# A change to a kernel

A Trainium2 kernel in raw Bass. Each change is traced through the code before it is run; then its result is given, and at the end why.

## The inputs

From the reference program:

~~~python
kernel_name = 'mk_rec_standalone_d1_rec_r8_06926e'
_drawn_inputs = setup_inputs
def setup_inputs(seed: int=0):
    np.random.seed(seed)
    _w = jnp.asarray
    def _rec_inputs():
        import jax
        import jax.numpy as jnp
        _rk = jax.random.key(seed)
        r_inputs = -0.000292821 + 1.00034 * jax.random.normal(jax.random.fold_in(_rk, 1), (1024, 32, 64), jnp.float32)
        return r_inputs
    r_inputs = _rec_inputs()
    def _L0_rec_setup():
        import jax, jax.numpy as jnp
        import numpy as np
        B, F_SIZE, DIM = (256, 32, 64)
        LAYER_SIZES = (128, 128)
        def _cin_forward(inputs, Ws, bs):
            batch, _, dim = inputs.shape
            x0 = inputs
            h = inputs
            finals = []
            n_layers = len(Ws)
            for i in range(n_layers):
                H = h.shape[1]
                M = x0.shape[1]
                z = jnp.einsum('bhd,bmd->bhmd', h, x0).reshape(batch, H * M, dim)
                out = jnp.einsum('bcd,oc->bod', z, Ws[i]) + bs[i][None, :, None]
                out = jax.nn.relu(out)
                size = Ws[i].shape[0]
                if i != n_layers - 1:
                    h = out[:, :size // 2, :]
                    finals.append(out[:, size // 2:, :])
                else:
                    finals.append(out)
            result = jnp.concatenate(finals, axis=1)
            return jnp.sum(result, axis=-1)
        key = jax.random.key(seed)
        k1, k2, k3 = jax.random.split(key, 3)
        inputs = jax.random.normal(k1, (B, F_SIZE, DIM), dtype=jnp.float32)
        W0 = jax.random.normal(k2, (128, F_SIZE * F_SIZE), dtype=jnp.float32) * 0.03
        b0 = jnp.zeros((128,), dtype=jnp.float32)
        W1 = jax.random.normal(k3, (128, 64 * F_SIZE), dtype=jnp.float32) * 0.03
        b1 = jnp.zeros((128,), dtype=jnp.float32)
        return {'inputs': inputs, 'W0': W0, 'b0': b0, 'W1': W1, 'b1': b1}
    _L0_rec_all = _L0_rec_setup()
    _L0_rec_in = {k: v for k, v in _L0_rec_all.items() if k in ('W0', 'b0', 'W1', 'b1')}
    del _L0_rec_all
    return {'r_inputs': r_inputs, 'L0_rec_W0': _L0_rec_in['W0'], 'L0_rec_b0': _L0_rec_in['b0'], 'L0_rec_W1': _L0_rec_in['W1'], 'L0_rec_b1': _L0_rec_in['b1']}
def setup_inputs(seed=0):
    import zlib
    import numpy as np
    out = dict(_drawn_inputs(seed))
    spreads = {'L0_rec_b0': (0.0, 0.1), 'L0_rec_b1': (0.0, 0.1)}
    factors = {}
    for name, (base, spread) in spreads.items():
        noise = np.random.default_rng([zlib.crc32(name.encode()), seed]).standard_normal(out[name].shape)
        drawn = base * np.exp(spread * noise) if base else spread * noise
        out[name] = jnp.asarray(drawn.astype(out[name].dtype))
    for name, factor in factors.items():
        out[name] = (out[name] * factor).astype(out[name].dtype)
    return out
~~~

## The kernel

This version passes the check below.

~~~python
from contextlib import ExitStack
import concourse.bass as bass
from concourse import mybir
F32 = mybir.dt.float32
F32R = mybir.dt.float32r
ALU = mybir.AluOpType
ACT = mybir.ActivationFunctionType
AX_X = mybir.AxisListType.X
P = 128
N = 512
DIM = 64
BPC = N // DIM
BODY = 4
RING = 4
GPC = 5
LOADS = 5
def past(count, n):
    return not isinstance(count, int) or count >= n
def build(nc, xT, w0, w0swap, w1, wuv, sel, b0, b1, outT):
    S = xT.shape[1]
    CHUNKS = S // N
    BATCH = S // DIM
    assert CHUNKS % BODY == 0 and (BODY * GPC) % RING == 0
    with ExitStack() as ctx:
        def sb(name, shape, dt=F32):
            return ctx.enter_context(nc.sbuf_tensor(name, shape, dt))
        def sem(name):
            return ctx.enter_context(nc.semaphore(name))
        q = sb("q", [P, BODY, 4, N])
        a = sb("a", [P, BODY, N])
        uv = sb("uv", [P, BODY, 2, N])
        z = sb("z", [P, RING, 4, N])
        zuv = sb("zuv", [P, 2, N])
        w0_sb = sb("w0_sb", [P, 4, P])
        w0s_sb = sb("w0s_sb", [P, 4, P])
        w1_sb = sb("w1_sb", [P, 16, P])
        wuv_sb = sb("wuv_sb", [P, P])
        sel_sb = sb("sel_sb", [P, 4, P])
        selr = sb("selr", [P, 4, P], F32R)
        b0_sb = sb("b0_sb", [P, 1])
        b1_sb = sb("b1_sb", [P, 1])
        r0 = sb("r0", [P, 2, N])
        hs = sb("hs", [P, 2, N], F32R)
        r1 = sb("r1", [P, 2, N])
        sum0 = sb("sum0", [P, BATCH])
        sum1 = sb("sum1", [P, BATCH])
        p_ps = ctx.enter_context(nc.psum_tensor("p_ps", [P, 4, N], F32))
        out0 = ctx.enter_context(nc.psum_tensor("out0", [P, 2, N], F32))
        out1 = ctx.enter_context(nc.psum_tensor("out1", [P, 2, N], F32))
        weights_loaded = sem("weights_loaded")
        x_loaded = [sem(f"x_loaded{s}") for s in range(BODY)]
        w_ready = sem("w_ready")
        sel_ready = sem("sel_ready")
        z_ready = sem("z_ready")
        zuv_ready = sem("zuv_ready")
        group_done = sem("group_done")
        layer0_done = sem("layer0_done")
        r0_ready = sem("r0_ready")
        hh_ready = sem("hh_ready")
        hl_ready = sem("hl_ready")
        p_ready = sem("p_ready")
        r1_ready = sem("r1_ready")
        sum0_ready = sem("sum0_ready")
        sum1_ready = sem("sum1_ready")
        stored = sem("stored")
        block = ctx.enter_context(nc.Block())
        def x_rows(pattern, row, c):
            return bass.AP(xT.tensor, row * S + c * N, [[st * S, n] for st, n in pattern] + [[1, N]])
        def run(eng, chunk):
            for c in range(BODY):
                chunk(c, c)
            with eng.Fori(BODY, CHUNKS - BODY, BODY) as base:
                for k in range(BODY):
                    chunk(base + k, k)
            for k in range(BODY):
                chunk(CHUNKS - BODY + k, k)
        def group1(c, j):
            return c * GPC + 2 + j - (isinstance(c, int) and c == CHUNKS - 1)
        def slot1(c, k, j):
            return (k * GPC + 2 + j - (isinstance(c, int) and c == CHUNKS - 1)) % RING
        def visit(c):
            return c // BODY + 1
        @block.sync
        def _(sp):
            def load(c, k):
                if past(c, BODY):
                    sp.wait_ge(z_ready, (c - BODY) * GPC + 6)
                sp.dma_start(q[:, k], x_rows([(0, 16), (4, 8), (1, 4)], 0, c)).then_inc(x_loaded[k], 16)
                sp.dma_start(a[0:96, k], x_rows([(4, 3), (1, 4), (4, 8)], 4, c)).then_inc(x_loaded[k], 16)
                sp.dma_start(a[96:128, k], x_rows([(1, 4), (4, 8)], 44, c)).then_inc(x_loaded[k], 16)
                sp.dma_start(uv[:, k, 0], x_rows([(0, 8), (1, 16)], 0, c)).then_inc(x_loaded[k], 16)
                sp.dma_start(uv[:, k, 1], x_rows([(0, 2), (1, 64)], 76, c)).then_inc(x_loaded[k], 16)
            run(sp, load)
            sp.wait_ge(sum0_ready, CHUNKS)
            sp.wait_ge(sum1_ready, CHUNKS)
            sp.dma_start(outT[0:64, :], sum0[64:128, :]).then_inc(stored, 16)
            sp.dma_start(outT[64:192, :], sum1[:, :]).then_inc(stored, 16)
            sp.wait_ge(stored, 32)
        @block.scalar
        def _(act):
            for dst, src in ((w0_sb, w0), (w0s_sb, w0swap), (w1_sb, w1), (wuv_sb, wuv), (sel_sb, sel), (b0_sb, b0), (b1_sb, b1)):
                act.dma_start(dst[:], src).then_inc(weights_loaded, 16)
            act.wait_ge(weights_loaded, 7 * 16)
            nc.scalar.activation(selr[:], sel_sb[:], ACT.Copy).then_inc(sel_ready, 1)
            def relu0(c, k):
                act.wait_ge(layer0_done, c + 1)
                if past(c, 2):
                    act.wait_ge(sum0_ready, c - 1)
                    act.wait_ge(hl_ready, c - 1)
                    act.wait_ge(p_ready, c - 1)
                nc.scalar.activation(r0[:, k % 2], out0[:, k % 2], ACT.Relu, bias=b0_sb[:]).then_inc(r0_ready, 1)
                nc.scalar.activation(hs[0:64, k % 2], out0[0:64, k % 2], ACT.Relu, bias=b0_sb[0:64]).then_inc(hh_ready, 1)
            def relu1(c, k):
                act.wait_ge(group_done, group1(c, 3) + 1)
                if past(c, 2):
                    act.wait_ge(sum1_ready, c - 1)
                nc.scalar.activation(r1[:, k % 2], out1[:, k % 2], ACT.Relu, bias=b1_sb[:]).then_inc(r1_ready, 1)
            relu0(0, 0)
            def chunk(c, k):
                if past(c, 1):
                    relu1(c - 1, (k - 1) % BODY)
                if not (isinstance(c, int) and c + 1 >= CHUNKS):
                    relu0(c + 1, (k + 1) % BODY)
            run(act, chunk)
            relu1(CHUNKS - 1, BODY - 1)
        @block.vector
        def _(dve):
            dve.wait_ge(weights_loaded, 7 * 16)
            nc.vector.tensor_tensor(w0_sb[:], w0_sb[:], w0s_sb[:], ALU.add).then_inc(w_ready, 1)
            def products0(c, k, g, slot):
                dve.wait_ge(x_loaded[k], 16 * LOADS * visit(c))
                if past(g, RING):
                    dve.wait_ge(group_done, g - RING + 1)
                nc.vector.tensor_tensor(z[:, slot], a[:, k].unsqueeze(1).to_broadcast([P, 4, N]), q[:, k], ALU.mult).then_inc(z_ready, 1)
                if past(c, 2):
                    dve.wait_ge(layer0_done, c - 1)
                nc.vector.tensor_tensor(zuv[:, k % 2], uv[:, k, 0], uv[:, k, 1], ALU.mult).then_inc(zuv_ready, 1)
            def products1(c, k, j, g, slot):
                if j == 0:
                    dve.wait_ge(p_ready, c + 1)
                if past(g, RING):
                    dve.wait_ge(group_done, g - RING + 1)
                nc.vector.tensor_tensor(z[:, slot], p_ps[:], q[:, k, j].unsqueeze(1).to_broadcast([P, 4, N]), ALU.mult).then_inc(z_ready, 1)
            def low_h(c, k):
                dve.wait_ge(r0_ready, c + 1)
                dve.wait_ge(hh_ready, c + 1)
                nc.vector.tensor_tensor(hs[64:128, k % 2], r0[0:64, k % 2], hs[0:64, k % 2].bitcast(F32), ALU.subtract).then_inc(hl_ready, 1)
            def sums0(c, k):
                nc.vector.tensor_reduce(sum0[64:128, bass.ds(c * BPC, BPC)], r0[64:128, k % 2].rearrange("p (b d) -> p b d", d=DIM), AX_X, ALU.add).then_inc(sum0_ready, 1)
            def sums1(c, k):
                dve.wait_ge(r1_ready, c + 1)
                nc.vector.tensor_reduce(sum1[:, bass.ds(c * BPC, BPC)], r1[:, k % 2].rearrange("p (b d) -> p b d", d=DIM), AX_X, ALU.add).then_inc(sum1_ready, 1)
            products0(0, 0, 0, 0)
            products0(1, 1, 1, 1)
            low_h(0, 0)
            sums0(0, 0)
            def chunk(c, k):
                for j in range(4):
                    products1(c, k, j, group1(c, j), slot1(c, k, j))
                    if j == 2 and not (isinstance(c, int) and c + 1 >= CHUNKS):
                        low_h(c + 1, (k + 1) % BODY)
                if not (isinstance(c, int) and c + 1 >= CHUNKS):
                    sums0(c + 1, (k + 1) % BODY)
                if past(c, 1):
                    sums1(c - 1, (k - 1) % BODY)
                if not (isinstance(c, int) and c + 2 >= CHUNKS):
                    products0(c + 2, (k + 2) % BODY, c * GPC + 6, (k * GPC + 6) % RING)
            run(dve, chunk)
            sums1(CHUNKS - 1, BODY - 1)
        @block.tensor
        def _(pe):
            pe.wait_ge(w_ready, 1)
            pe.wait_ge(sel_ready, 1)
            def contract0(c, k, g, slot):
                if past(c, 2):
                    pe.wait_ge(r0_ready, c - 1)
                    pe.wait_ge(hh_ready, c - 1)
                pe.wait_ge(z_ready, g + 1)
                for j in range(4):
                    last = nc.tensor.matmul(out0[:, k % 2], w0_sb[:, j], z[:, slot, j], start=j == 0, stop=False)
                last.then_inc(group_done, 1)
                pe.wait_ge(zuv_ready, c + 1)
                nc.tensor.matmul(out0[:, k % 2], wuv_sb[0:64], zuv[0:64, k % 2], start=False, stop=True).then_inc(layer0_done, 1)
            def contract1(c, k, j, g, slot):
                if j == 0 and past(c, 2):
                    pe.wait_ge(r1_ready, c - 1)
                pe.wait_ge(z_ready, g + 1)
                for i in range(4):
                    last = nc.tensor.matmul(out1[:, k % 2], w1_sb[:, 4 * j + i], z[:, slot, i], start=j + i == 0, stop=j + i == 6)
                last.then_inc(group_done, 1)
            def select(c, k):
                pe.wait_ge(hl_ready, c + 1)
                pe.wait_ge(hh_ready, c + 1)
                if past(c, 1):
                    pe.wait_ge(z_ready, c * GPC + 1)
                for i in range(4):
                    last = nc.tensor.matmul(p_ps[:, i], selr[:, i], hs[:, k % 2], start=True, stop=True)
                last.then_inc(p_ready, 1)
            contract0(0, 0, 0, 0)
            contract0(1, 1, 1, 1)
            select(0, 0)
            def chunk(c, k):
                for j in range(4):
                    contract1(c, k, j, group1(c, j), slot1(c, k, j))
                    if j == 1 and not (isinstance(c, int) and c + 1 >= CHUNKS):
                        select(c + 1, (k + 1) % BODY)
                if not (isinstance(c, int) and c + 2 >= CHUNKS):
                    contract0(c + 2, (k + 2) % BODY, c * GPC + 6, (k * GPC + 6) % RING)
            run(pe, chunk)
def kernel(r_inputs, L0_rec_W0, L0_rec_b0, L0_rec_W1, L0_rec_b1):
    import numpy as np
    import concourse.bacc as bacc
    from concourse.bass_utils import run_bass_kernel_spmd
    x = np.asarray(r_inputs)
    B, M, D = x.shape
    xT = np.ascontiguousarray(np.transpose(x, (1, 0, 2))).reshape(M, B * D)
    f = np.arange(16)
    xT = np.concatenate([xT, xT[0:12], xT[16:32], xT[16:32]] + [xT[4 * (f // 4) + e] for e in range(4)], axis=0)
    s, i, mb = (t.reshape(-1) for t in np.meshgrid(np.arange(4), np.arange(4), np.arange(8), indexing="ij"))
    block = np.where(s < 3, (mb + s + 1) % 8, 4 + mb % 4)
    fa = 4 * block + i
    w0t = np.ascontiguousarray(np.asarray(L0_rec_W0).T)
    w0t = np.concatenate([w0t, np.zeros((1, 128), w0t.dtype)], axis=0)
    fq = 4 * mb[:, None] + np.arange(4)[None, :]
    w0 = w0t[fa[:, None] * 32 + fq]
    w0swap = w0t[np.where((block != mb)[:, None], fq * 32 + fa[:, None], 1024)]
    wuv = np.concatenate([w0t[f * 32 + 4 * (f // 4) + e] for e in range(4)], axis=0)
    wuv = np.concatenate([wuv, wuv], axis=0)
    w1 = np.asarray(L0_rec_W1).reshape(128, 16, 4, 8, 4).transpose(1, 3, 4, 2, 0).reshape(128, 16, 128)
    sel = np.zeros((128, 4, 128), np.float32)
    r = np.arange(128)
    for ii in range(4):
        sel[4 * (r // 8) + ii, ii, r] = 1
        sel[64 + 4 * (r // 8) + ii, ii, r] = 1
    arrays = {"xT": xT, "w0": w0, "w0swap": w0swap, "w1": w1, "wuv": wuv, "sel": sel,
              "b0": np.asarray(L0_rec_b0).reshape(128, 1), "b1": np.asarray(L0_rec_b1).reshape(128, 1)}
    arrays = {n: np.ascontiguousarray(v) for n, v in arrays.items()}
    nc = bacc.Bacc("TRN2", target_bir_lowering=False, num_devices=1)
    args = [nc.dram_tensor(n, v.shape, mybir.dt.from_np(v.dtype), kind="ExternalInput").ap() for n, v in arrays.items()]
    outT = nc.dram_tensor("outT", (192, B), F32, kind="ExternalOutput").ap()
    build(nc, *args, outT)
    res = run_bass_kernel_spmd(nc, [arrays], core_ids=[0])
    return np.ascontiguousarray(res.results[0]["outT"].T)
~~~

## The check

Each version is built for the chip and then run in the instruction-level simulator with its race detector on. The run must end, and the outputs must be finite and agree with the reference within bounds. A version can fail by a data race, a semaphore race, a deadlock, NaN or inf, wrong values, a read of memory that it has not written, or a refusal by the build. The simulator fills memory that was never written with NaN and refuses most reads of bytes that still belong to an earlier tile.

## Change 1, to the kernel above

~~~diff
--- before.py
+++ after.py
@@ -14,6 +14,10 @@
 RING = 4
 GPC = 5
 LOADS = 5
+BY_POOL = (4, 4, 0, 4, 0)
+BY_DVE = (0, 0, 0, 0, 2)
+SPLIT = tuple(p + d for p, d in zip(BY_POOL, BY_DVE))
+NATIVE1 = 8
 def past(count, n):
     return not isinstance(count, int) or count >= n
 def build(nc, xT, w0, w0swap, w1, wuv, sel, b0, b1, outT):
@@ -27,15 +31,27 @@
         def sem(name):
             return ctx.enter_context(nc.semaphore(name))
         q = sb("q", [P, BODY, 4, N])
-        a = sb("a", [P, BODY, N])
-        uv = sb("uv", [P, BODY, 2, N])
+        a = sb("a", [P, 2, N])
+        uv = sb("uv", [P, 2, 2, N])
         z = sb("z", [P, RING, 4, N])
+        zh = sb("zh", [P, RING, 4, N], F32R)
+        zl = sb("zl", [P, RING, 4, N], F32R)
         zuv = sb("zuv", [P, 2, N])
+        zuvs = sb("zuvs", [P, 2, N], F32R)
+        stage = z[:].rearrange("p r s n -> p r (s n)")
+        w0_st = stage[:, 0, 0:4 * P].rearrange("p (s n) -> p s n", n=P)
+        w0s_st = stage[:, 0, 4 * P:8 * P].rearrange("p (s n) -> p s n", n=P)
+        wuv_st = stage[:, 0, 8 * P:9 * P]
+        sel_st = stage[:, 1, 0:4 * P].rearrange("p (s n) -> p s n", n=P)
+        w1_st = stage[:, 2, :].rearrange("p (s n) -> p s n", n=P)
         w0_sb = sb("w0_sb", [P, 4, P])
-        w0s_sb = sb("w0s_sb", [P, 4, P])
-        w1_sb = sb("w1_sb", [P, 16, P])
-        wuv_sb = sb("wuv_sb", [P, P])
-        sel_sb = sb("sel_sb", [P, 4, P])
+        w0h = sb("w0h", [P, 4, P], F32R)
+        w0l = sb("w0l", [P, 4, P], F32R)
+        w1_sb = sb("w1_sb", [P, 4, P])
+        w1h = sb("w1h", [P, 16, P], F32R)
+        w1l = sb("w1l", [P, 16, P], F32R)
+        wuvh = sb("wuvh", [P, P], F32R)
+        wuvl = sb("wuvl", [P, P], F32R)
         selr = sb("selr", [P, 4, P], F32R)
         b0_sb = sb("b0_sb", [P, 1])
         b1_sb = sb("b1_sb", [P, 1])
@@ -49,10 +65,16 @@
         out1 = ctx.enter_context(nc.psum_tensor("out1", [P, 2, N], F32))
         weights_loaded = sem("weights_loaded")
         x_loaded = [sem(f"x_loaded{s}") for s in range(BODY)]
-        w_ready = sem("w_ready")
-        sel_ready = sem("sel_ready")
+        wsym_ready = sem("wsym_ready")
+        wh_ready = sem("wh_ready")
+        wl_ready = sem("wl_ready")
         z_ready = sem("z_ready")
+        zh_ready = sem("zh_ready")
+        zl_ready = sem("zl_ready")
+        zl_pool_ready = sem("zl_pool_ready")
         zuv_ready = sem("zuv_ready")
+        zuvh_ready = sem("zuvh_ready")
+        zuvl_ready = sem("zuvl_ready")
         group_done = sem("group_done")
         layer0_done = sem("layer0_done")
         r0_ready = sem("r0_ready")
@@ -78,6 +100,13 @@
             return c * GPC + 2 + j - (isinstance(c, int) and c == CHUNKS - 1)
         def slot1(c, k, j):
             return (k * GPC + 2 + j - (isinstance(c, int) and c == CHUNKS - 1)) % RING
+        def upto(c, j, made):
+            each = [n > 0 for n in made]
+            return 2 * each[4] + c * sum(each) + sum(each[:j + 1]) - (each[4] and isinstance(c, int) and c == CHUNKS - 1)
+        def upto0(c, made):
+            if isinstance(c, int) and c < 2:
+                return (c + 1) * (made[4] > 0)
+            return upto(c - 2, 4, made)
         def visit(c):
             return c // BODY + 1
         @block.sync
@@ -86,10 +115,12 @@
                 if past(c, BODY):
                     sp.wait_ge(z_ready, (c - BODY) * GPC + 6)
                 sp.dma_start(q[:, k], x_rows([(0, 16), (4, 8), (1, 4)], 0, c)).then_inc(x_loaded[k], 16)
-                sp.dma_start(a[0:96, k], x_rows([(4, 3), (1, 4), (4, 8)], 4, c)).then_inc(x_loaded[k], 16)
-                sp.dma_start(a[96:128, k], x_rows([(1, 4), (4, 8)], 44, c)).then_inc(x_loaded[k], 16)
-                sp.dma_start(uv[:, k, 0], x_rows([(0, 8), (1, 16)], 0, c)).then_inc(x_loaded[k], 16)
-                sp.dma_start(uv[:, k, 1], x_rows([(0, 2), (1, 64)], 76, c)).then_inc(x_loaded[k], 16)
+                if past(c, 2):
+                    sp.wait_ge(zuv_ready, c - 1)
+                sp.dma_start(a[0:96, k % 2], x_rows([(4, 3), (1, 4), (4, 8)], 4, c)).then_inc(x_loaded[k], 16)
+                sp.dma_start(a[96:128, k % 2], x_rows([(1, 4), (4, 8)], 44, c)).then_inc(x_loaded[k], 16)
+                sp.dma_start(uv[:, k % 2, 0], x_rows([(0, 8), (1, 16)], 0, c)).then_inc(x_loaded[k], 16)
+                sp.dma_start(uv[:, k % 2, 1], x_rows([(0, 2), (1, 64)], 76, c)).then_inc(x_loaded[k], 16)
             run(sp, load)
             sp.wait_ge(sum0_ready, CHUNKS)
             sp.wait_ge(sum1_ready, CHUNKS)
@@ -98,10 +129,24 @@
             sp.wait_ge(stored, 32)
         @block.scalar
         def _(act):
-            for dst, src in ((w0_sb, w0), (w0s_sb, w0swap), (w1_sb, w1), (wuv_sb, wuv), (sel_sb, sel), (b0_sb, b0), (b1_sb, b1)):
-                act.dma_start(dst[:], src).then_inc(weights_loaded, 16)
-            act.wait_ge(weights_loaded, 7 * 16)
-            nc.scalar.activation(selr[:], sel_sb[:], ACT.Copy).then_inc(sel_ready, 1)
+            for dst, src in ((w0_st, w0), (w0s_st, w0swap), (w1_st, w1), (wuv_st, wuv), (sel_st, sel), (b0_sb[:], b0), (b1_sb[:], b1),
+                             (w1_sb[:], w1[:, NATIVE1:NATIVE1 + 4])):
+                act.dma_start(dst, src).then_inc(weights_loaded, 16)
+            act.wait_ge(weights_loaded, 8 * 16)
+            nc.scalar.activation(w1h[:], w1_st, ACT.Copy).then_inc(wh_ready, 1)
+            nc.scalar.activation(wuvh[:], wuv_st, ACT.Copy).then_inc(wh_ready, 1)
+            nc.scalar.activation(selr[:], sel_st, ACT.Copy).then_inc(wh_ready, 1)
+            act.wait_ge(wsym_ready, 1)
+            nc.scalar.activation(w0h[:], w0_sb[:], ACT.Copy).then_inc(wh_ready, 1)
+            def high(g, j, slot):
+                if SPLIT[j]:
+                    act.wait_ge(z_ready, g + 1)
+                    nc.scalar.activation(zh[:, slot, 0:SPLIT[j]], z[:, slot, 0:SPLIT[j]], ACT.Copy).then_inc(zh_ready, 1)
+            def high_uv(c, k):
+                act.wait_ge(zuv_ready, c + 1)
+                if past(c, 2):
+                    act.wait_ge(layer0_done, c - 1)
+                nc.scalar.activation(zuvs[:, k % 2], zuv[:, k % 2], ACT.Copy).then_inc(zuvh_ready, 1)
             def relu0(c, k):
                 act.wait_ge(layer0_done, c + 1)
                 if past(c, 2):
@@ -115,26 +160,65 @@
                 if past(c, 2):
                     act.wait_ge(sum1_ready, c - 1)
                 nc.scalar.activation(r1[:, k % 2], out1[:, k % 2], ACT.Relu, bias=b1_sb[:]).then_inc(r1_ready, 1)
+            high(0, 4, 0)
+            high_uv(0, 0)
+            high(1, 4, 1)
+            high_uv(1, 1)
             relu0(0, 0)
             def chunk(c, k):
-                if past(c, 1):
-                    relu1(c - 1, (k - 1) % BODY)
-                if not (isinstance(c, int) and c + 1 >= CHUNKS):
-                    relu0(c + 1, (k + 1) % BODY)
+                for j in range(4):
+                    high(group1(c, j), j, slot1(c, k, j))
+                    if j == 0 and past(c, 1):
+                        relu1(c - 1, (k - 1) % BODY)
+                    if j == 1 and not (isinstance(c, int) and c + 1 >= CHUNKS):
+                        relu0(c + 1, (k + 1) % BODY)
+                if not (isinstance(c, int) and c + 2 >= CHUNKS):
+                    high(c * GPC + 6, 4, (k * GPC + 6) % RING)
+                    high_uv(c + 2, k % BODY)
             run(act, chunk)
             relu1(CHUNKS - 1, BODY - 1)
+        @block.gpsimd
+        def _(pool):
+            def low(count, j, slot):
+                if BY_POOL[j]:
+                    pool.wait_ge(zh_ready, count)
+                    nc.gpsimd.tensor_tensor(zl[:, slot, 0:BY_POOL[j]], z[:, slot, 0:BY_POOL[j]],
+                                            zh[:, slot, 0:BY_POOL[j]].bitcast(F32), ALU.subtract).then_inc(zl_pool_ready, 1)
+            low(1, 4, 0)
+            low(2, 4, 1)
+            def chunk(c, k):
+                for j in range(4):
+                    low(upto(c, j, SPLIT), j, slot1(c, k, j))
+                if not (isinstance(c, int) and c + 2 >= CHUNKS):
+                    low(upto(c, 4, SPLIT), 4, (k * GPC + 6) % RING)
+            run(pool, chunk)
         @block.vector
         def _(dve):
-            dve.wait_ge(weights_loaded, 7 * 16)
-            nc.vector.tensor_tensor(w0_sb[:], w0_sb[:], w0s_sb[:], ALU.add).then_inc(w_ready, 1)
+            dve.wait_ge(weights_loaded, 8 * 16)
+            nc.vector.tensor_tensor(w0_sb[:], w0_st, w0s_st, ALU.add).then_inc(wsym_ready, 1)
+            dve.wait_ge(wh_ready, 3)
+            nc.vector.tensor_tensor(w1l[:], w1_st, w1h[:].bitcast(F32), ALU.subtract).then_inc(wl_ready, 1)
+            nc.vector.tensor_tensor(wuvl[:], wuv_st, wuvh[:].bitcast(F32), ALU.subtract).then_inc(wl_ready, 1)
+            dve.wait_ge(wsym_ready, 1)
+            dve.wait_ge(wh_ready, 4)
+            nc.vector.tensor_tensor(w0l[:], w0_sb[:], w0h[:].bitcast(F32), ALU.subtract).then_inc(wl_ready, 1)
+            dve.wait_ge(wl_ready, 3)
+            def low(count, j, slot):
+                if BY_DVE[j]:
+                    dve.wait_ge(zh_ready, count)
+                    some = slice(BY_POOL[j], SPLIT[j])
+                    nc.vector.tensor_tensor(zl[:, slot, some], z[:, slot, some], zh[:, slot, some].bitcast(F32), ALU.subtract).then_inc(zl_ready, 1)
+            def low_uv(c, k):
+                dve.wait_ge(zuvh_ready, c + 1)
+                nc.vector.tensor_tensor(zuvs[64:128, k % 2], zuv[64:128, k % 2], zuvs[64:128, k % 2].bitcast(F32), ALU.subtract).then_inc(zuvl_ready, 1)
             def products0(c, k, g, slot):
                 dve.wait_ge(x_loaded[k], 16 * LOADS * visit(c))
                 if past(g, RING):
                     dve.wait_ge(group_done, g - RING + 1)
-                nc.vector.tensor_tensor(z[:, slot], a[:, k].unsqueeze(1).to_broadcast([P, 4, N]), q[:, k], ALU.mult).then_inc(z_ready, 1)
+                nc.vector.tensor_tensor(z[:, slot], a[:, k % 2].unsqueeze(1).to_broadcast([P, 4, N]), q[:, k], ALU.mult).then_inc(z_ready, 1)
                 if past(c, 2):
                     dve.wait_ge(layer0_done, c - 1)
-                nc.vector.tensor_tensor(zuv[:, k % 2], uv[:, k, 0], uv[:, k, 1], ALU.mult).then_inc(zuv_ready, 1)
+                nc.vector.tensor_tensor(zuv[:, k % 2], uv[:, k % 2, 0], uv[:, k % 2, 1], ALU.mult).then_inc(zuv_ready, 1)
             def products1(c, k, j, g, slot):
                 if j == 0:
                     dve.wait_ge(p_ready, c + 1)
@@ -151,12 +235,20 @@
                 dve.wait_ge(r1_ready, c + 1)
                 nc.vector.tensor_reduce(sum1[:, bass.ds(c * BPC, BPC)], r1[:, k % 2].rearrange("p (b d) -> p b d", d=DIM), AX_X, ALU.add).then_inc(sum1_ready, 1)
             products0(0, 0, 0, 0)
+            low(1, 4, 0)
+            low_uv(0, 0)
             products0(1, 1, 1, 1)
             low_h(0, 0)
             sums0(0, 0)
             def chunk(c, k):
                 for j in range(4):
                     products1(c, k, j, group1(c, j), slot1(c, k, j))
+                    if j == 0:
+                        if not (isinstance(c, int) and c + 1 >= CHUNKS):
+                            low(upto0(c + 1, SPLIT), 4, (k * GPC + 1) % RING)
+                            low_uv(c + 1, (k + 1) % BODY)
+                    else:
+                        low(upto(c, j - 1, SPLIT), j - 1, slot1(c, k, j - 1))
                     if j == 2 and not (isinstance(c, int) and c + 1 >= CHUNKS):
                         low_h(c + 1, (k + 1) % BODY)
                 if not (isinstance(c, int) and c + 1 >= CHUNKS):
@@ -165,29 +257,45 @@
                     sums1(c - 1, (k - 1) % BODY)
                 if not (isinstance(c, int) and c + 2 >= CHUNKS):
                     products0(c + 2, (k + 2) % BODY, c * GPC + 6, (k * GPC + 6) % RING)
+                low(upto(c, 3, SPLIT), 3, slot1(c, k, 3))
             run(dve, chunk)
             sums1(CHUNKS - 1, BODY - 1)
         @block.tensor
         def _(pe):
-            pe.wait_ge(w_ready, 1)
-            pe.wait_ge(sel_ready, 1)
+            pe.wait_ge(wh_ready, 4)
+            pe.wait_ge(wl_ready, 3)
+            def contract(out, slot, j, count, starts, stops, w, wh, wl):
+                if SPLIT[j]:
+                    pe.wait_ge(zh_ready, count(SPLIT))
+                for n in range(SPLIT[j]):
+                    nc.tensor.matmul(out, wh(n), zh[:, slot, n], start=starts and n == 0, stop=False)
+                    last = nc.tensor.matmul(out, wl(n), zh[:, slot, n], start=False, stop=False)
+                for n in range(SPLIT[j], 4):
+                    last = nc.tensor.matmul(out, w(n), z[:, slot, n], start=starts and n == 0, stop=stops and n == 3 and not SPLIT[j])
+                if BY_DVE[j]:
+                    pe.wait_ge(zl_ready, count(BY_DVE))
+                if BY_POOL[j]:
+                    pe.wait_ge(zl_pool_ready, count(BY_POOL))
+                for n in range(SPLIT[j]):
+                    last = nc.tensor.matmul(out, wh(n), zl[:, slot, n], start=False, stop=stops and n == SPLIT[j] - 1)
+                last.then_inc(group_done, 1)
             def contract0(c, k, g, slot):
                 if past(c, 2):
                     pe.wait_ge(r0_ready, c - 1)
                     pe.wait_ge(hh_ready, c - 1)
                 pe.wait_ge(z_ready, g + 1)
-                for j in range(4):
-                    last = nc.tensor.matmul(out0[:, k % 2], w0_sb[:, j], z[:, slot, j], start=j == 0, stop=False)
-                last.then_inc(group_done, 1)
-                pe.wait_ge(zuv_ready, c + 1)
-                nc.tensor.matmul(out0[:, k % 2], wuv_sb[0:64], zuv[0:64, k % 2], start=False, stop=True).then_inc(layer0_done, 1)
+                contract(out0[:, k % 2], slot, 4, lambda made: upto0(c, made), True, False,
+                         lambda n: w0_sb[:, n], lambda n: w0h[:, n], lambda n: w0l[:, n])
+                pe.wait_ge(zuvh_ready, c + 1)
+                pe.wait_ge(zuvl_ready, c + 1)
+                nc.tensor.matmul(out0[:, k % 2], wuvh[:], zuvs[:, k % 2], start=False, stop=False)
+                nc.tensor.matmul(out0[:, k % 2], wuvl[:], zuvs[:, k % 2], start=False, stop=True).then_inc(layer0_done, 1)
             def contract1(c, k, j, g, slot):
                 if j == 0 and past(c, 2):
                     pe.wait_ge(r1_ready, c - 1)
                 pe.wait_ge(z_ready, g + 1)
-                for i in range(4):
-                    last = nc.tensor.matmul(out1[:, k % 2], w1_sb[:, 4 * j + i], z[:, slot, i], start=j + i == 0, stop=j + i == 6)
-                last.then_inc(group_done, 1)
+                contract(out1[:, k % 2], slot, j, lambda made: upto(c, j, made), j == 0, j == 3,
+                         lambda n: w1_sb[:, 4 * j + n - NATIVE1], lambda n: w1h[:, 4 * j + n], lambda n: w1l[:, 4 * j + n])
             def select(c, k):
                 pe.wait_ge(hl_ready, c + 1)
                 pe.wait_ge(hh_ready, c + 1)
@@ -197,8 +305,8 @@
                     last = nc.tensor.matmul(p_ps[:, i], selr[:, i], hs[:, k % 2], start=True, stop=True)
                 last.then_inc(p_ready, 1)
             contract0(0, 0, 0, 0)
+            select(0, 0)
             contract0(1, 1, 1, 1)
-            select(0, 0)
             def chunk(c, k):
                 for j in range(4):
                     contract1(c, k, j, group1(c, j), slot1(c, k, j))
~~~

### Trace

1. Diff in order, facts only.
 - Constants: SPLIT = (4,4,0,4,2), from BY_POOL (4,4,0,4,0) and BY_DVE (0,0,0,0,2); NATIVE1 = 8.
 - Buffers: `a` and `uv` go from four to two slots; `zh`, `zl`, `zuvs` and high/low weights appear; weight staging is laid over `z` slots 0 to 2.
 - Semaphores: wsym, wh, wl, zh, zl, zl_pool, zuvh, zuvl.
 - `upto`/`upto0` compute the counts.
 - SP: an extra `zuv_ready` wait before `a` and `uv`.
 - ACT: weight rounding, `high`, `high_uv`, the relus now placed between the `high` calls. Pool: a new block of subtractions. DVE: low weights, `low`, `low_uv`.
 - PE: `contract` with split products; `select(0, 0)` moves ahead of `contract0(1, ...)`.

2. Space, per partition in bytes. q, z, zh, zl: 131072. a 4096, uv 8192, zuv and zuvs 8192. w0 triple 6144, w1_sb 2048, w1h and w1l 16384, wuv pair 1024, selr 2048. r0, hs, r1: 12288. The sums, with BATCH = 1024: 8192. Total 199680 plus two biases, against about 212992 usable by the Trainium skill's SBUF page. PSUM stays at 4+2+2 = 8 banks.

3. Does the first product overwrite staging still being read? Slot 0 holds w0, w0swap, wuv; slot 1 sel; slot 2 w1 (16*128 = 2048 elements, the whole slot). ACT reads w1_st, wuv_st, sel_st as its first three `wh_ready` increments, and DVE passes `dve.wait_ge(wh_ready, 3)`. DVE's own stage reads end in `wl_ready` 3, waited on before `products0(0...)`; the w0 add is covered by `wsym_ready`. All stage readers are finished by then.

4. Weight reads on PE. `wh_ready` 4 follows ACT's wait for 8*16 and for `wsym_ready`, so w0_sb and w1_sb (filled by DMA) are also complete. w1_sb is used only when SPLIT[j] is 0, j = 2: index 4*2+n-8 = n, matching `w1[:, 8:12]`. `wl_ready` 3 covers the low parts.

5. Are the counts right? ACT's `zh_ready` order: two initial j=4 groups, then j0, j1, j3, j4 per chunk. `upto(0,0,SPLIT)` = 2+0+1 = 3, the third increment. `upto0(2)` = upto(0,4) = 2+4 = 6: two initial, three, one. Middle: `upto0(c)` = 4c-2. Last: through chunk 126 there are 2+4*126+3 = 509, so chunk 127 j0 is number 510; the formula gives 2+508+1-1 = 510. BY_DVE: upto0(c) = c+1, one low per chunk. BY_POOL: 3c+1, 3c+2, 3c+3 for j0, j1, j3, in Pool's issue order. Each semaphore has one incrementing engine, so no two engines can meet the same threshold.

6. Slots. DVE's delayed low for chunk c+1 uses `(k * GPC + 1) % RING`; that group was (c-1)*5+6 = 5c+1, the same slot. At c = 126, k = 2: 11%4 = 3, and 631%4 = 3. The final chunk's groups 636 to 639 follow 635, agreeing with `slot1`.

7. Can `zh`, `zl` or `z` be overwritten early? `products` for g waits `group_done` g-3, so group g-4 is finished. `last` in `contract` is the final matmul, after PE waited zh and zl (DVE or Pool) for that group. Hence ACT's, DVE's and Pool's reads of z and zh precede that increment. `high` follows `z_ready` g+1 and Pool follows `zh_ready`, so their writes inherit it. Group j=4 uses n = 0,1 split and reads z directly for n = 2,3; nothing unwritten in zh or zl is read.

8. DVE read-after-write needs a wait, by the Trainium skill's VectorE page. `low` reads z after `zh_ready`, itself after `z_ready`. `low_uv` reads zuv after `zuvh_ready`, after `zuv_ready`. The w0l subtraction waits `wsym_ready`. All three are ordered by semaphores.

9. Two-slot inputs. Load c overwrites a and uv of c-2 after `sp.wait_ge(zuv_ready, c - 1)`: at c = 2 value 1, which products0(0) gives last, after its `a` read on the same FIFO engine. q keeps its four-slot wait. x_loaded[k] still receives 80 per visit, and the next visit's q load follows a product made after the previous wait. `zuv` and `zuvs` reuse waits `layer0_done` c-1, after PE waited `zuvl_ready`.

10. Startup deadlock? contract0(0) needs zl 1 and zuvl 1, both issued after products0(0). relu0(0) then follows high(1) and high_uv(1), fed by products0(1). low_h(0) enables select(0), now before contract0(1). contract0(1) needs zl 2, issued after products1(0,0), which needs p_ready 1. The moved select supplies it; under the old order that would have been a cycle.

11. Middle trip c. products1(c,0) needs select(c), issued in PE chunk c-1 after j1. low(c+1) and low_uv(c+1) follow, releasing contract0(c+1). products1(c,3) waits group_done 5c+2, which is contract0(c+1): already released. ACT runs high j0, relu1(c-1), high j1, relu0(c+1); relu0 needs contract0(c+1), also released, and high j1 needs products1(c,1), waiting only for group 5c-1. low_h(c+1) after products1(c,2) therefore proceeds. select(c+1) waits z_ready 5c+6 from products1(c,3), independent of it. products0(c+2) needs group 5c+2, contract1(c,0), fed by ACT and Pool. In chunk 127 no low, relu0 or contract0 remains; no cycle appears.

12. Values. wh·zh + wl·zh + wh·zl drops only wl·zl. For uv, zuvs holds high in partitions 0-63 and low in 64-127; the wuv rows are duplicated in the host code, so K=128 sums (wh+wl)(h+l). In out0 and out1, start is set only on n = 0 of j = 0 or of the layer-0 group; the bank's later matmuls accumulate, and stop falls on the true last one (j=3, zl n=3; wuvl).

13. Operand legality. Pool touches SBUF only, aligned over all partitions. `low_uv` has every operand starting at partition 64, so the VectorE quadrant hang does not apply. DVE already writes F32R through a subtract into hs; Pool's F32R output is new, and the Trainium skill does not say whether it is refused. `2 * each[4] + c * sum(each)` puts an integer before a loop expression; the builder's code for that is unseen.

14. Weighing: no fault was found. The riskiest accesses are products over the staging in z, closed by `dve.wait_ge(wh_ready, 3)` and `dve.wait_ge(wl_ready, 3)`, and the delayed low of contract0(1), closed by the moved select. The remaining doubt is a build refusal of Pool's F32R output. A pass is expected.

Verdict before the run: it passes the check (chance of passing: 86 in 100).

### Result

The version passed the check.

## Why change 1 passed

A near version deadlocked:

~~~text
DeadlockException: Deadlock detected!
simulate(): machine quiescent with 32 timeline(s) still parked — deadlock:
  core 0 I-1140: parked on SemWait { wait: SyncWait { sync_type: semaphore, id: 110, ant_name: Some("zl_ready"), wait_mode: sem_ge_imm, wait_value: Some(2), wait_reg: None }, receive_overhead_ns: 29 }
  core 0 I-2177: parked on SemWait { wait: SyncWait { sync_type: semaphore, id: 108, ant_name: Some("z_ready"), wait_mode: sem_ge_reg, wait_value: None, wait_reg: Some("SP_tmp_83") }, receive_overhead_ns: 0 }
[cut]
~~~

From that version to this one:

~~~diff
--- before.py
+++ after.py
@@ -306,6 +306,6 @@
                 last.then_inc(p_ready, 1)
             contract0(0, 0, 0, 0)
+            select(0, 0)
             contract0(1, 1, 1, 1)
-            select(0, 0)
             def chunk(c, k):
                 for j in range(4):
~~~

The place most likely to break was startup. `contract0(1, 1, 1, 1)` now contains `pe.wait_ge(zl_ready, count(BY_DVE))`, and `upto0(1, BY_DVE)` is 2. DVE's second `low` is issued in chunk 0 only after `products1(0, 0, ...)`, which starts with `dve.wait_ge(p_ready, c + 1)`, that is `p_ready` 1. Only `select(0, 0)` raises `p_ready` to 1. PE executes its stream in order, so `select(0, 0)` has to stand before `contract0(1, 1, 1, 1)`; the new order puts it there.

The near version differs only in placing it after. Its message shows I-1140 parked on `zl_ready` with wait value 2, which matches that wait: PE waits for DVE's `low`, DVE for `p_ready`, and `p_ready` for a `select` queued behind PE's wait. I-2177, parked on `z_ready` with a register value, is likely SP's load loop starved downstream.

The old kernel used the late order safely: its `contract0(1, ...)` needed only `z_ready` 2 and `zuv_ready` 2, both from `products0(1, ...)`, which precedes every `products1`. The deciding rule, that no wait may depend on an instruction queued behind it on the same engine, comes from the code, and the message agrees.

On a chip. No chip run of this version is shown, and a pass in the simulator leaves that open.

The trace in hindsight. The forecast was right. Step 10 decided it: it named `zl` 2, `p_ready` 1 and the moved `select`, and predicted the cycle that the near version's run shows.

Step 11 has a false phrase: "In chunk 127 no low, relu0 or contract0 remains". Pool still issues three `low` subtractions there, for j = 0, 1 and 3, and `contract1` waits for them; only DVE issues none. They follow `zh_ready` alone, so no cycle results.

Step 13 left two points resting on unseen builder code: Pool's F32R output, and the integer added before a loop expression. The pass settles both for the build and the simulator.

To carry over. When an instruction gains a wait on another engine's new step, trace what that step sits behind in its own queue at startup, and check that nothing it needs is queued behind the waiting instruction.
